# A change to a kernel

A Trainium2 kernel in raw Bass. Each change is traced through the code before it is run; then its result is given, and at the end why.

## The inputs

The reference program's inputs, by name, type and shape:

~~~text
x: float32 [8, 128, 512]
ctx_1024: float32 [8, 2048, 512]
L0_xattn_wq: float32 [512, 512]
L0_xattn_bq: float32 [512]
L0_xattn_wk: float32 [512, 512]
L0_xattn_bk: float32 [512]
L0_xattn_wv: float32 [512, 512]
L0_xattn_bv: float32 [512]
L0_xattn_wo: float32 [512, 512]
L0_xattn_bo: float32 [512]
L0_attn_Wq: float32 [1024, 512]
L0_attn_Wk: float32 [1024, 512]
L0_attn_Wv: float32 [1024, 512]
L0_attn_Wo: float32 [512, 1024]
L0_attn_lq1: float32 [16, 32]
L0_attn_lk1: float32 [16, 32]
L0_attn_lq2: float32 [16, 32]
L0_attn_lk2: float32 [16, 32]
L0_attn_rms_scale: float32 [64]
L0_ffn_gate_w: float32 [512, 8]
L0_ffn_gate_b: float32 [8]
L0_ffn_expert_w: float32 [8, 512, 512]
L0_ffn_expert_b: float32 [8, 512]
~~~

## The kernel

This version passes the check below. Parts that the changes do not touch are left out, as marked.

~~~python
from contextlib import ExitStack
import numpy as np
import concourse.bass as bass
from concourse import mybir
F32 = mybir.dt.float32
F32R = mybir.dt.float32r
BF16 = mybir.dt.bfloat16
ALU = mybir.AluOpType
ACT = mybir.ActivationFunctionType
AX = mybir.AxisListType
RMAX = bass.bass_isa.ReduceOp.max
P = 128
B = 8
D = 512
KD = D // P
KV = 2048
NB = KV // P
HD = 32
G = D // P
# ... lines 20 to 34 left out
def f32(ap):
    return ap.bitcast(F32)
def reached(engine, sem, count):
    if not isinstance(count, int) or count > 0:
        engine.wait_ge(sem, count)
# ... lines 40 to 44 left out
class Shared:
    def __init__(self, nc, ctx):
        def sem(name):
            return ctx.enter_context(nc.semaphore(name))
        self.ident = ctx.enter_context(nc.sbuf_tensor("ident", [P, P], F32))
        self.o_st = ctx.enter_context(nc.sbuf_tensor("b_o", [P, 2, P], F32))
        base = nc.sbuf_base
        ctx.enter_context(nc.sbuf_tensor("arena", [P, 2 * KD * KV], F32))
        side = nc.sbuf_base
        ctx.enter_context(nc.sbuf_tensor("side", [P, KD * KV], F32))
# ... lines 55 to 58 left out
        self.w_sb = [at(2 * QUARTER + (i + 1) * KD * D, f"w_sb{i}", KD, D) for i in range(3)]
        self.cT = [at(i * QUARTER, f"cT{i}", 2, KD, 512, dt=F32R) for i in range(2)]
        self.v = at(2 * QUARTER, "v_sb", NB * D)
        self.x1 = at(0, "x1", B, D)
        self.o_sb = at(QUARTER, "o_sb", G, B, P)
# ... lines 64 to 78 left out
        self.hi_done = sem("b_hi_done")
        self.split_done = sem("b_split_done")
# ... lines 81 to 84 left out
        self.raw_in = [sem(f"raw_in{i}") for i in range(2)]
        self.x_in = sem("x_in")
# ... lines 87 to 94 left out
class Norm:
    def __init__(self, nc, ctx, name, parts=((0, B),)):
        self.nc = nc
        self.parts = parts
# ... lines 99 to 104 left out
        self.step = ctx.enter_context(nc.semaphore(f"{name}_step"))
        self.root_ready = ctx.enter_context(nc.semaphore(f"{name}_root_ready"))
    def first_step(self, part):
        return sum(2 * (t1 - t0) + 6 for t0, t1 in self.parts[:part])
# ... lines 109 to 112 left out
    def vector(self, dve, part=0):
        nc = self.nc
        t0, t1 = self.parts[part]
        cols = slice(t0, t1)
        n = self.first_step(part)
        for t in range(t0, t1):
            n += 1
            dve.wait_ge(self.step, n)
            nc.vector.bn_aggr(self.mv[:, t, :], self.stats[:, t, :]).then_inc(self.step, 1)
        n += t1 - t0
        dve.wait_ge(self.step, n)
        nc.vector.tensor_scalar(self.veps[:, cols], self.mv[:, cols, 1], EPS, None, ALU.add).then_inc(self.step, 1)
        dve.wait_ge(self.root_ready, part + 1)
        nc.vector.reciprocal(self.rstd[:, cols], self.root[:, cols]).then_inc(self.step, 1)
        dve.wait_ge(self.step, n + 2)
        nc.vector.tensor_tensor(self.tmp[:, cols], self.rstd[:, cols], self.rstd[:, cols],
                                ALU.mult).then_inc(self.step, 1)
        dve.wait_ge(self.step, n + 3)
        nc.vector.tensor_tensor(self.tmp[:, cols], self.tmp[:, cols], self.veps[:, cols],
                                ALU.mult).then_inc(self.step, 1)
        dve.wait_ge(self.step, n + 4)
        nc.vector.tensor_scalar(self.tmp[:, cols], self.tmp[:, cols], -0.5, 1.5, ALU.mult,
                                ALU.add).then_inc(self.step, 1)
        dve.wait_ge(self.step, n + 5)
        nc.vector.tensor_tensor(self.rstd[:, cols], self.rstd[:, cols], self.tmp[:, cols],
                                ALU.mult).then_inc(self.step, 1)
    def done(self, dve, part=0):
        dve.wait_ge(self.step, self.first_step(part + 1))
    def scalar(self, act, part=0):
        t0, t1 = self.parts[part]
        act.wait_ge(self.step, self.first_step(part + 1) - 5)
        self.nc.scalar.activation(self.root[:, t0:t1], self.veps[:, t0:t1], ACT.Sqrt).then_inc(self.root_ready, 1)
    def apply(self, x, out, t):
        return self.nc.vector.tensor_scalar(out, x, self.mv[:, t, 0:1], self.rstd[:, t:t + 1],
                                            ALU.subtract, ALU.mult)
def key_place(b, g, c):
    return (g * 4 + c if b % 2 == 0 else c * 4 + g) * 512
# ... lines 150 to 161 stand in the diff
    with ExitStack() as ctx:
        def sb(name, shape, dt=F32):
            return ctx.enter_context(nc.sbuf_tensor(name, shape, dt))
        def sem(name):
            return ctx.enter_context(nc.semaphore(name))
        ident, w_sb, wkT, wvT, cT, v = shared.ident, shared.w_sb, shared.wkT, shared.wvT, shared.cT, shared.v
        cin_in = shared.cin_in
        bq = sb("a_bq", [P, KD])
        bk = sb("a_bk", [P, KD])
        wqT = [sb(f"a_wqT{i}", [P, KD, D], F32R) for i in range(2)]
        xT = [sb(f"a_xT{i}", [P, KD, TOK], F32R) for i in range(2)]
        q_st = sb("a_q", [P, 4, 512])
# ... lines 174 to 179 stand in the diff
        full = sem("a_full")
        w_hi = sem("a_w_hi")
        w_lo = sem("a_w_lo")
        x_hi = sem("a_x_hi")
        x_lo = sem("a_x_lo")
        normed = sem("a_normed")
        q_done = sem("a_q_done")
# ... lines 187 to 199 stand in the diff
        block = ctx.enter_context(nc.Block())
# ... lines 201 to 229 stand in the diff
                             q_st[:, n % 4, :].rearrange("p (b t) -> p b t", b=4)).then_inc(q_out[n % 4], 16)
# ... lines 231 to 236 stand in the diff
                count = counted(kind, i, j)
                if kind == "w":
                    pe.wait_ge(w_lo, count)
                elif kind == "c":
                    pe.wait_ge(shared.split_done, count)
                elif kind == "x":
                    pe.wait_ge(x_lo, count)
                elif kind == "k":
                    pe.wait_ge(shared.k_done, count)
                elif kind == "v":
                    pe.wait_ge(shared.v_done, count)
                else:
                    pe.wait_ge(q_done, count)
            pe.wait_ge(const, 2)
            for u, (kind, i, j) in enumerate(order):
                if u >= RING:
                    wait_evicted(*order[u - RING])
                out = bank[u % RING]
                if kind == "w":
                    if j == 0:
                        pe.wait_ge(w_in[i], 16)
                    for o in range(KD):
                        last = nc.tensor.transpose(out[:, o * P:(o + 1) * P], w_sb[i][:, o, j * P:(j + 1) * P],
                                                   ident[:, :])
                elif kind == "c":
                    h, kk = divmod(j, 2)
                    if kk == 0:
                        pe.wait_ge(cin_in[h], 16 * (i + 1))
                    for k in range(2):
                        for o in range(2):
                            last = nc.tensor.transpose(out[:, (2 * k + o) * P:(2 * k + o + 1) * P],
                                                       cin[:, h, o, (2 * kk + k) * P:(2 * kk + k + 1) * P], ident[:, :])
                elif kind == "x":
                    if j == 0:
                        pe.wait_ge(normed, 4 * i + 4)
                    for t in range(4):
                        last = nc.tensor.transpose(out[:, t * P:(t + 1) * P], xs[4 * i + t][:, j * P:(j + 1) * P],
                                                   ident[:, :])
                elif kind == "k":
                    if j == 0:
                        pe.wait_ge(w_lo, counted("w", 0, KD - 1))
                        pe.wait_ge(shared.split_done, counted("c", 0, 3))
                    for k in range(KD):
                        last = product(nc, out[:, :], [a[:, k, j * P:(j + 1) * P] for a in wkT],
                                       [a[:, 0, k, :] for a in cT], k == 0, k == KD - 1)
                elif kind == "v":
                    if j == 0:
                        pe.wait_ge(w_lo, counted("w", 1, KD - 1))
                    for k in range(KD):
                        last = product(nc, out[:, :], [a[:, 0, k, j * P:(j + 1) * P] for a in cT],
                                       [a[:, k, :] for a in wvT], k == 0, k == KD - 1)
                else:
                    if j == 0:
                        pe.wait_ge(w_lo, counted("w", 2, KD - 1))
                        pe.wait_ge(x_lo, counted("x", i, KD - 1))
                    for k in range(KD):
                        last = product(nc, out[:, :], [a[:, k, j * P:(j + 1) * P] for a in wqT],
                                       [a[:, k, i * 512:(i + 1) * 512] for a in xT], k == 0, k == KD - 1)
                last.then_inc(full, 1)
        @block.scalar
        def _(act):
# ... lines 298 to 305 stand in the diff
                    nc.scalar.activation(weights[i][1][0][:, j, :], out[:, :], ACT.Copy).then_inc(w_hi, 1)
                elif kind == "c":
                    nc.scalar.activation(context_place(cT[0], i, j), two(out), ACT.Copy).then_inc(shared.hi_done, 1)
                elif kind == "x":
                    nc.scalar.activation(xT[0][:, j, i * 512:(i + 1) * 512], out[:, :], ACT.Copy).then_inc(x_hi, 1)
                elif kind == "k":
                    at = key_place(0, j, 0)
                    nc.scalar.activation(kT[:, at:at + 512], out[:, :], ACT.Identity,
                                         bias=bk[:, j:j + 1]).then_inc(shared.k_done, 1)
                elif kind == "v":
                    nc.scalar.activation(v[:, j * D:(j + 1) * D], out[:, :], ACT.Copy).then_inc(shared.v_done, 1)
                else:
                    n = order_of["q"].index((kind, i, j))
                    if n >= 4:
                        act.wait_ge(q_out[n % 4], 16)
                    nc.scalar.activation(q_st[:, n % 4, :], out[:, :], ACT.Identity,
# ... lines 322 to 327 stand in the diff
                    norm.stats_of(xs[t], t)
            def applied(half):
# ... lines 330 to 346 stand in the diff
                    hi, lo = [a[:, j, :] for a in weights[i][1]]
                    dve.wait_ge(w_hi, count)
                    nc.vector.tensor_tensor(lo, out[:, :], f32(hi), ALU.subtract).then_inc(w_lo, 1)
                elif kind == "c":
                    hi, lo = [context_place(a, i, j) for a in cT]
                    dve.wait_ge(shared.hi_done, count)
                    nc.vector.tensor_tensor(lo, two(out), f32(hi), ALU.subtract).then_inc(shared.split_done, 1)
                elif kind == "x":
                    hi, lo = [a[:, j, i * 512:(i + 1) * 512] for a in xT]
                    dve.wait_ge(x_hi, count)
                    nc.vector.tensor_tensor(lo, out[:, :], f32(hi), ALU.subtract).then_inc(x_lo, 1)
def cross_attention(nc, x, ctx_in, w, q_d, o_d, cin, kT, shared):
    with ExitStack() as ctx:
        def sb(name, shape, dt=F32):
            return ctx.enter_context(nc.sbuf_tensor(name, shape, dt))
        def sem(name):
            return ctx.enter_context(nc.semaphore(name))
        SLOTS = B * G
        SLOT = 8
        CHUNK = 4
        BUFS = 7
        FIRST, LAST = SLOT, (SLOTS + 4) * SLOT + 3
        ADDS = 2 * CHUNK - 1
        MAXIMA = CHUNK * CHUNK
        TAIL = SLOTS - 4
        def steps(beat, first, every, count):
            n, r = divmod(beat - first, every)
            return n if r == 0 and 0 <= n < count else None
        def transposed(beat):
            n = steps(beat, -SLOT, 2, SLOTS * CHUNK)
            return None if n is None or n < 2 * CHUNK else divmod(n, CHUNK)
        def turned_next(beat):
            return transposed(beat + 2)
        def projected(beat):
            return divmod(beat, SLOT) if 0 <= beat < SLOTS * SLOT else None
# ... lines 382 to 406 left out
        after = [None] * BANKS
# ... lines 408 to 415 left out
        def value_places(b, t):
            c, i = divmod(t, CHUNK)
            first, step = ((t * D, P), (i * CHUNK * D + c * P, D), (c * D + i * P, CHUNK * D))[b % 3]
            return [first + g * step for g in range(G)]
        ident, cT, v = shared.ident, shared.cT, shared.v
        wkT, wvT = shared.wkT, shared.wvT
        ones = sb("b_ones", [P, HD])
        bk = sb("b_bk", [P, G])
        bv = sb("b_bv", [P, G])
# ... lines 425 to 432 left out
        oq = sb("b_oq", [P, P])
        o_st = shared.o_st
        work = [ctx.enter_context(nc.psum_tensor(f"b_work{i}", [P, 512], F32)) for i in range(BANKS)]
        psS = ctx.enter_context(nc.psum_tensor("b_psS", [P, HG, 512], F32))
        psO = ctx.enter_context(nc.psum_tensor("b_psO", [P, 512], F32))
        const = sem("b_const")
        turned = sem("b_turned")
        bias_in = sem("b_bias_in")
        q_in = [sem(f"b_q_in{i}") for i in range(3)]
        work_full = sem("b_work_full")
        hi_done, split_done, k_done, v_done = shared.hi_done, shared.split_done, shared.k_done, shared.v_done
        mx_done = sem("b_mx_done")
        s_moved = sem("b_s_moved")
        top_done = sem("b_top_done")
        spread_done = sem("b_spread_done")
        mb_done = sem("b_mb_done")
        s_full = sem("b_s_full")
        sub_done = sem("b_sub_done")
        exp_done = sem("b_exp_done")
        pv_done = sem("b_pv_done")
        sum_done = sem("b_sum_done")
        od_full = sem("b_od_full")
        rd_done = sem("b_rd_done")
        od_free = sem("b_od_free")
        o_done = sem("b_o_done")
        o_out = shared.o_out
        block = ctx.enter_context(nc.Block())
        @block.sync
        def _(sp):
            with nc.allow_non_contiguous_dma(reason="512 numbers"):
                sp.dma_start(bk[:, :], w["bk"].rearrange("(g p) -> p g", p=P)).then_inc(bias_in, 16)
                sp.dma_start(bv[:, :], w["bv"].rearrange("(g p) -> p g", p=P)).then_inc(bias_in, 16)
            for i in range(4):
                sp.wait_ge(shared.q_out[i], 32)
# ... lines 467 to 481 stand in the diff
                    load_queries(n // CHUNK + 3)
                n = normal_slot(beat - 1)
                if n is not None and n < SLOTS - 1:
                    b, g = divmod(n, G)
                    sp.wait_ge(o_done, n + 1)
                    sp.dma_start(o_d[g, b, :, :], o_st[:, n % 2, :]).then_inc(o_out[n % 2], 16)
                if beat == SLOTS * SLOT + 2:
                    sp.wait_ge(work_full, RING["V", SLOTS - 1, CHUNK - 1] + 1)
                    sp.dma_start(shared.wo, w["wo"].rearrange("(o p) d -> p o d", p=P)).then_inc(shared.wo_in, 16)
                    sp.dma_start(shared.x1, x.rearrange("b p d -> p b d")).then_inc(shared.x_in, 16)
                if n == SLOTS - 3:
                    for i in range(2):
                        sp.wait_ge(o_out[i], 16 * G * (B - 1) // 2)
                    for g in range(G):
                        sp.dma_start(shared.o_sb[:, g, 0:B - 1, :], o_d[g, 0:B - 1].rearrange("b p t -> p b t")
                                     ).then_inc(shared.o_in[0], 16)
                if n == SLOTS - 2:
                    for i in range(2):
                        sp.wait_ge(o_out[i], 16 * (SLOTS // 2 - i))
                    for g in range(G - 1):
                        sp.dma_start(shared.o_sb[:, g, B - 1, :], o_d[g, B - 1]).then_inc(shared.o_in[1], 16)
            sp.wait_ge(o_done, SLOTS)
            sp.dma_start(o_d[G - 1, B - 1, :, :], o_st[:, (SLOTS - 1) % 2, :]).then_inc(o_out[(SLOTS - 1) % 2], 16)
        @block.gpsimd
        def _(pool):
            nc.gpsimd.memset(ones[:, :], 1.0).then_inc(const, 1)
            def context_lo(p, k):
                pool.wait_ge(hi_done, p * CHUNK + k + 1)
                nc.gpsimd.tensor_tensor(cT[1][:, p % 2, k, :], cin[:, 1, k % 2, :], f32(cT[0][:, p % 2, k, :]),
                                        ALU.subtract).then_inc(split_done, 1)
            def sums(n):
                m, c = divmod(n, CHUNK)
                buf = n % BUFS
                pool.wait_ge(exp_done, n + 1)
# ... lines 516 to 530 left out
        def sums_of(n):
            m, c = divmod(n, CHUNK)
            return m * ADDS + 2 * c + 1
        @block.tensor
        def _(pe):
            pe.wait_ge(const, 1)
            def wait_evicted(unit):
                if unit is not None:
# ... lines 539 to 541 left out
                    elif kind == "V":
                        pe.wait_ge(v_done, m * CHUNK + n + 1)
                    elif kind == "M":
# ... lines 545 to 550 left out
            def keys(p, g):
                bank = bank_of(("K", p, g))
                if g == 0:
                    pe.wait_ge(split_done, (p + 1) * CHUNK)
                for k in range(KD):
                    last = product(nc, bank[:, :], [a[:, k, g * P:(g + 1) * P] for a in wkT],
                                   [a[:, p % 2, k, :] for a in cT], k == 0, k == KD - 1)
                last.then_inc(work_full, 1)
            def values(p, i):
                bank = bank_of(("V", p, i))
                for k in range(KD):
                    last = product(nc, bank[:, :], [a[:, p % 2, k, i * P:(i + 1) * P] for a in cT],
                                   [a[:, k, :] for a in wvT], k == 0, k == KD - 1)
                last.then_inc(work_full, 1)
            def keys_of(n):
                m, c = divmod(n, CHUNK)
                b, g = divmod(m, G)
                return m, c, key_place(b, g, c)
            def column_scores(n):
# ... lines 570 to 572 left out
                pe.wait_ge(k_done, (m // G * CHUNK + c) * CHUNK + m % G + 1)
# ... lines 574 to 580 left out
            def outputs(n):
                m, c = divmod(n, CHUNK)
                b, g = divmod(m, G)
# ... lines 584 to 614 left out
            def turn(kind, m, src, ready, count):
                bank = bank_of((kind, m, 0))
                pe.wait_ge(ready, count)
                for j in range(HG):
                    last = nc.tensor.transpose(bank[:, j * P:(j + 1) * P], src[:, j, :], ident[:, :])
                last.then_inc(work_full, 1)
            for beat in range(FIRST, LAST):
# ... lines 622 to 633 left out
                if (m := turned_slot(beat)) is not None:
                    turn("M", m, mx, mx_done, (m + 1) * MAXIMA)
                if (m := spread_slot(beat)) is not None:
                    turn("B", m, spread, spread_done, m + 1)
# ... lines 638 to 646 left out
        def _(act):
            act.wait_ge(bias_in, 32)
            for beat in range(FIRST, LAST):
                if beat > FIRST and (x0 := projected(beat - 1)) is not None:
                    p, u = x0
                    b, c = divmod(p, CHUNK)
                    if u < CHUNK:
                        i, bank = RING["K", p, u], work[BANK["K", p, u]]
                        act.wait_ge(work_full, i + 1)
                        if b:
                            act.wait_ge(s_full, ((b - 1) * G + c) * CHUNK + u + 1)
# ... lines 658 to 660 left out
                    else:
# ... lines 662 to 664 left out
                        if b:
                            act.wait_ge(pv_done, ((b - 1) * G + c) * CHUNK + u + 1)
                        at = value_places(b, c * CHUNK + u)
                        step = at[1] - at[0]
                        if step == P:
                            nc.scalar.activation(v[:, at[0]:at[0] + D], bank[:, :],
                                                 ACT.Copy).then_inc(v_done, 1)
                        else:
                            rows = v.rearrange("p (g r) -> p g r", r=step)
                            if step == D:
                                first = at[0] // D
                                out = rows[:, first:first + G, at[0] % D:at[0] % D + P]
                            else:
                                out = rows[:, :, at[0]:at[0] + P]
                            nc.scalar.activation(out, bank[:, :].rearrange("p (g r) -> p g r", g=G),
                                                 ACT.Copy).then_inc(v_done, 1)
                if (m := spread_slot(beat - 1)) is not None:
# ... lines 682 to 684 left out
                    nc.scalar.activation(mb[:, :], bank[:, :], ACT.Copy).then_inc(mb_done, 1)
                    if m == SLOTS - 1:
                        for k in range(KD):
                            act.wait_ge(shared.wo_full, k + 1)
                            nc.scalar.activation(shared.woT[0][:, k, :], psS[:, k, :], ACT.Copy).then_inc(shared.wo_hi, 1)
                if (x0 := transposed(beat)) is not None:
                    p, k = x0
                    act.wait_ge(turned, (p - 2) * CHUNK + k + 1)
                    nc.scalar.activation(cT[0][:, p % 2, k, :], cin[:, 1, k % 2, :], ACT.Copy).then_inc(hi_done, 1)
                if (m := spread_slot(beat)) is not None:
                    act.wait_ge(top_done, m + 1)
                    nc.scalar.activation(spread[:, :, :], top[:, m % 2, :].rearrange("p (j o) -> p j o", o=1)
                                         .broadcast_to([P, HG, P]), ACT.Copy).then_inc(spread_done, 1)
# ... lines 698 to 701 left out
                if (m := normal_slot(beat)) is not None:
                    g = m % G
# ... lines 704 to 708 left out
                if (n := move_step(beat)) is not None:
# ... lines 710 to 714 left out
                    nc.scalar.activation(s[:, n % BUFS, :, :].rearrange("p t (j q) -> p t j q", j=HG),
                                         psS[:, :, :].rearrange("p j (t q) -> p t j q", t=CHUNK),
                                         ACT.Copy).then_inc(s_moved, 1)
        @block.vector
        def _(dve):
            def context_turned(p, k):
                u = (p - 2) * CHUNK + k
                dve.wait_ge(shared.raw_in[k % 2], 16 * 4 * (u // 2 + 1))
                reached(dve, split_done, u - 2 + 2 * CHUNK + 1 if u >= 2 else 0)
                nc.vector.transpose(cin[:, 1, k % 2, :], cin[:, 0, k % 2, :]).then_inc(turned, 1)
            dve.wait_ge(bias_in, 32)
            context_turned(2, 0)
            for beat in range(FIRST, LAST):
                if (n := exp_step(beat)) is not None:
                    m, c = divmod(n, CHUNK)
# ... lines 730 to 732 left out
                    nc.vector.tensor_tensor(
                        s[:, n % BUFS, :, :], s[:, n % BUFS, :, :],
                        mb[:, :].rearrange("p (o n) -> p o n", o=1).broadcast_to([P, CHUNK, HG * P]),
                        ALU.subtract).then_inc(sub_done, 1)
# ... lines 737 to 742 left out
                if (m := normal_slot(beat)) is not None:
                    if m == SLOTS - 1:
                        for k in range(KD):
                            dve.wait_ge(shared.wo_hi, k + 1)
                            nc.vector.tensor_tensor(shared.woT[1][:, k, :], psS[:, k, :], f32(shared.woT[0][:, k, :]),
                                                    ALU.subtract).then_inc(shared.wo_lo, 1)
# ... lines 749 to 768 left out
def transpose_units(nc, pe, bank, ident, src, blocks, u, full, lo_done):
    for k in range(src.shape[2] // P):
        for o4 in range(blocks // 4):
# ... lines 772 to 776 left out
            last.then_inc(full, 1)
            u += 1
    return u
class SelfConstants:
    def __init__(self, nc, ctx):
        def sb(name, shape, dt=F32):
            return ctx.enter_context(nc.sbuf_tensor(name, shape, dt))
# ... lines 784 to 790 left out
def output_projection(nc, w, w_next, o_d, wn, consts, shared):
    with ExitStack() as ctx:
        def sb(name, shape, dt=F32):
            return ctx.enter_context(nc.sbuf_tensor(name, shape, dt))
        def sem(name):
            return ctx.enter_context(nc.semaphore(name))
        ident, o_sb, woT, x1, x1T = shared.ident, shared.o_sb, shared.woT, shared.x1, shared.x1T
        oT = [sb(f"c_oT{i}", [P, G, TOK], F32R) for i in range(2)]
# ... lines 799 to 818 left out
        full = sem("c_full")
        hi_done = sem("c_hi")
# ... lines 821 to 828 left out
        def _(sp):
            for i in range(2):
                sp.wait_ge(shared.o_out[i], 16 * G * B // 2)
            sp.dma_start(o_sb[:, G - 1, B - 1, :], o_d[G - 1, B - 1]).then_inc(shared.o_in[1], 16)
# ... lines 833 to 843 left out
        def _(pool):
            pool.wait_ge(b_in, 16)
            pool.wait_ge(shared.x_in, 16)
            pool.wait_ge(o_lo, len(batches) * G)
# ... lines 848 to 856 left out
        def _(pe):
            u = 0
            pe.wait_ge(shared.wo_lo, KD)
            for t in range(B):
                for i, (_, b0, _, _) in enumerate(batches):
                    if t == b0:
                        pe.wait_ge(o_lo, (i + 1) * G)
                reached(pe, lo_done, u - 3)
                for g in range(G):
                    last = product(nc, bank[u % 4][:, :], [a[:, g, t * P:(t + 1) * P] for a in oT],
                                   [a[:, g, :] for a in woT], g == 0, g == G - 1)
                last.then_inc(full, 1)
# ... lines 869 to 871 left out
            for half in range(2):
                pe.wait_ge(normed, 4 * half + 4)
                u = transpose_units(nc, pe, bank, ident[:, :], xn[:, 4 * half:4 * half + 4, :], 4, u, full, lo_done)
# ... lines 875 to 879 left out
        def _(act):
            for n, (u, (hi, _)) in enumerate(places()):
                if u == U_X:
                    for part, b0, b1, i in batches:
                        act.wait_ge(shared.o_in[i], 16 * G)
                        for g in range(G):
                            nc.scalar.activation(oT[0][:, g, part], o_sb[:, g, b0:b1, :].rearrange("p b t -> p (b t)"),
                                                 ACT.Copy).then_inc(o_hi, 1)
# ... lines 888 to 890 left out
                act.wait_ge(full, u + 1)
                nc.scalar.activation(hi, bank[u % 4][:, :], ACT.Copy).then_inc(hi_done, 1)
# ... lines 893 to 895 left out
        def _(dve):
            at = list(places())
            def lo(n):
                u, (hi, low) = at[n]
                dve.wait_ge(hi_done, n + 1)
                nc.vector.tensor_tensor(low, bank[u % 4][:, :], f32(hi), ALU.subtract).then_inc(lo_done, 1)
            for i, (part, b0, b1, _) in enumerate(batches):
                for g in range(G):
                    dve.wait_ge(o_hi, i * G + g + 1)
                    nc.vector.tensor_tensor(oT[1][:, g, part], o_sb[:, g, b0:b1, :].rearrange("p b t -> p (b t)"),
                                            f32(oT[0][:, g, part]), ALU.subtract).then_inc(o_lo, 1)
# ... lines 907 to 912 left out
            for t in range(B):
                dve.wait_ge(bo_ready, t + 1)
                dve.wait_ge(full, t + 1)
# ... lines 916 to 919 left out
                if t == 1:
                    dve.wait_ge(lam_exp, 1)
                    nc.vector.tensor_tensor(lam_d[:, :], lam_e[:, 1:2], lam_e[:, 0:1], ALU.subtract).then_inc(lam_step, 1)
# ... lines 923 to 925 left out
                if t == B // 2 - 1:
                    norm.vector(dve, 0)
                    norm.done(dve, 0)
# ... lines 929 to 932 left out
            norm.done(dve, 1)
# ... lines 934 to 946 left out
class SelfBuffers:
    def __init__(self, nc, ctx, wn_at, shared):
        base = nc.sbuf_base
        ctx.enter_context(nc.sbuf_tensor("wT", [P, 4 * KD * W2], F32))
# ... lines 951 to 960 left out
        self.on = at(7 * W2, "e_on", W2, origin=wn_at)
# ... lines 962 to 967 left out
def self_projections(nc, w, q2_d, k2_d, v2, wn, bufs, consts, shared):
    with ExitStack() as ctx:
        def sb(name, shape, dt=F32):
            return ctx.enter_context(nc.sbuf_tensor(name, shape, dt))
        def sem(name):
            return ctx.enter_context(nc.semaphore(name))
# ... lines 974 to 977 left out
        w_in = shared.wqk_in
        full = sem("d_full")
        hi_done = sem("d_hi")
        done = sem("d_done")
# ... lines 982 to 987 left out
        weights = (w["Wq"], w["Wk"], w["Wv"])
        @block.sync
        def _(sp):
            def load(i):
                sp.dma_start(wn[:, i % 2, :, :], weights[i].rearrange("(o p) d -> p o d", p=P)
                             ).then_inc(w_in[i % 2], 16)
            sp.dma_start(shared.Wo, w["Wo"].rearrange("(o p) d -> p o d", p=P)).then_inc(shared.Wo_in, 16)
            sp.wait_ge(full, U_KT)
            load(2)
            for n in range(2 * PU):
# ... lines 998 to 1000 left out
                sp.wait_ge(done, u + 1)
# ... lines 1002 to 1005 left out
            sp.wait_ge(full, U_V)
# ... lines 1007 to 1009 left out
        def _(pe):
            def weight(i, u):
                pe.wait_ge(w_in[i % 2], 16 * (i // 2 + 1))
                return transpose_units(nc, pe, bank, ident[:, :], wn[:, i % 2, :, :], KB, u, full, done)
            def heads(r, u, first):
                pe.wait_ge(done, first)
                for blk in range(KB):
                    for half in range(2):
                        pe.wait_ge(done, u - len(bank) + 1)
# ... lines 1019 to 1021 left out
                        last.then_inc(full, 1)
# ... lines 1023 to 1030 left out
            u = transpose_units(nc, pe, bank, ident[:, :], shared.Wo, KD, u, full, done)
            pe.wait_ge(done, U_K)
            for t in range(1):
                for half in range(2):
                    pe.wait_ge(done, u - len(bank) + 1)
# ... lines 1036 to 1038 left out
                    last.then_inc(full, 1)
                    u += 1
        def places():
            u = n = 0
            for kind, r in (("w", 0), ("w", 1), ("h", 0), ("w", 0), ("h", 1), ("o", 1)):
                for i in range(PU if kind == "h" else TU):
                    if kind == "o":
                        yield u, None, [a[:, i, :] for a in woT]
                    elif kind == "w":
# ... lines 1048 to 1053 left out
        def _(act):
            for u, n, place in places():
                if n is None:
                    act.wait_ge(full, u + 1)
                    nc.scalar.activation(place[0], bank[u % 8][:, :], ACT.Copy).then_inc(hi_done, 1)
        @block.vector
        def _(dve):
            split = 0
            for u, n, place in places():
                if n is None:
                    split += 1
                    dve.wait_ge(hi_done, split)
                    nc.vector.tensor_tensor(place[1], bank[u % 8][:, :], f32(place[0]), ALU.subtract).then_inc(done, 1)
                else:
                    dve.wait_ge(full, u + 1)
                    if n >= 4:
                        dve.wait_ge(st_out[n % 4], 16 * (n // 4))
                    if n < PU:
                        nc.vector.tensor_scalar(place, bank[u % 8][:, :], -SCALE, None, ALU.mult).then_inc(done, 1)
                    else:
                        nc.vector.tensor_copy(place, bank[u % 8][:, :]).then_inc(done, 1)
            for i in range(2):
                u = U_V + i
                dve.wait_ge(full, u + 1)
                nc.vector.tensor_copy(v2[:, i // 2, (i % 2) * 512:(i % 2 + 1) * 512],
                                      bank[u % 8][:, :]).then_inc(done, 1)
def differential_attention_and_experts(nc, w_next, out_d, q2_d, k2_d, v2, bufs, consts, shared, norm):
    with ExitStack() as ctx:
        def sb(name, shape, dt=F32):
            return ctx.enter_context(nc.sbuf_tensor(name, shape, dt))
        def sem(name):
            return ctx.enter_context(nc.semaphore(name))
# ... lines 1086 to 1089 left out
        k2, q2, woT, sm, o_sb, sq, on, oT = (bufs.k2, bufs.q2, bufs.woT, bufs.sm, bufs.o_sb, bufs.sq,
                                             bufs.on, bufs.oT)
# ... lines 1092 to 1107 left out
        w_hi = sem("e_w_hi")
        w_lo = sem("e_w_lo")
# ... lines 1110 to 1161 left out
        for e in range(NE):
            for t in range(B):
                units.append(("e", e, t))
# ... lines 1165 to 1187 left out
        def _(sp):
# ... lines 1189 to 1198 left out
            with nc.allow_non_contiguous_dma(reason="the gate's weights, 16 KB"):
# ... lines 1200 to 1213 left out
        def _(pool):
            def normed(b, hf, i, turned):
                pool.wait_ge(norm_step, b * 12 + (6 * hf - 12))
                if turned:
# ... lines 1218 to 1223 left out
            def root_of_mean(b, hf):
# ... lines 1225 to 1236 left out
                nc.gpsimd.tensor_tensor(nt[:, heads], three[:, heads], nt[:, heads], ALU.subtract).then_inc(norm_step, 1)
# ... lines 1238 to 1255 left out
            for e in range(1, NE):
                r = e % 2
                pool.wait_ge(expert_hi, e + 1)
                nc.gpsimd.tensor_tensor(ws[1][:, r, :, :], shared.experts[:, r, :, :], f32(ws[0][:, r, :, :]),
                                        ALU.subtract).then_inc(expert_lo[r], 1)
        @block.tensor
        def _(pe):
# ... lines 1263 to 1266 left out
            def scores(b, hf):
                pe.wait_ge(qk_in[hf], b * 32 + 32)
                for u in range(N):
                    for j in range(HG):
                        rows = slice(j * HD, (j + 1) * HD)
                        last = nc.tensor.matmul(psS[:, j, u, :], q2[rows, hf, u, :], k2[rows, hf, u, :],
# ... lines 1273 to 1280 left out
            def outputs(b, hf, turned):
                p = 1 - hf
                reached(pe, o_copied, b * 2 + (hf - 2))
                if turned:
                    pe.wait_ge(w_lo, b * 2 + (hf - 4))
# ... lines 1286 to 1303 left out
            def project(b, ks):
                if ks[0] % 4 == 0:
                    pe.wait_ge(w_lo, b * 2 + (ks[0] // 4 - 5))
# ... lines 1307 to 1314 left out
            def values(b, h, end):
                if h == 1:
                    pe.wait_ge(v_done[0], b + 1)
                elif end:
# ... lines 1319 to 1339 left out
            def experts():
                pe.wait_ge(expert_lo[0], 1)
                for n, (kind, e, t) in enumerate(units):
                    if (kind, e, t) == ("e", 0, 2):
                        pe.wait_ge(w_lo, 2 * B)
# ... lines 1345 to 1370 left out
                    else:
# ... lines 1372 to 1375 left out
                        rows = slice(t * 32, (t + 1) * 32)
                        nc.tensor.matmul(bank, gateT[rows, e, :], bias[rows, :], start=True,
# ... lines 1378 to 1412 left out
        def _(act):
            def batch(b, front, back, out, end):
                if not front and not back and out:
                    norm.scalar(act, 0)
                for hf in range(2):
                    def turned_maps(ago, i):
# ... lines 1419 to 1421 left out
                        nc.scalar.activation(aT[:, i, :, :], psA[:, :, :], ACT.Copy).then_inc(aT_done, 1)
# ... lines 1423 to 1436 left out
                    if values_left(b, front) and hf == 1:
                        act.wait_ge(v_full, b * 2 + 1)
                        nc.scalar.activation(v2[:, b + 1, half(0)], psW[:, :], ACT.Copy).then_inc(v_done[0], 1)
                    if front:
                        exponentials(1)
                    if out:
                        act.wait_ge(w_full, b * 2 + (hf - 3))
                        reached(act, y_full, b * 2 + (hf - 5))
                        nc.scalar.activation(oT[0][:, 4 * hf:4 * hf + 4, :].rearrange("p k t -> p (k t)"), psO[hf][:, :],
                                             ACT.Copy, scale=rs[:, 0:1]).then_inc(w_hi, 1)
                    if b == B + 1 and hf == 0:
                        act.wait_ge(v_full, 2 * (B - 1))
                        act.wait_ge(gate_in, 32)
                        nc.scalar.activation(gws[0][:, :, :], gw[:, :, :], ACT.Copy).then_inc(gw_hi, 1)
# ... lines 1451 to 1455 left out
                    if back if hf == 0 else front:
                        act.wait_ge(pv_done, b * 4 + 2 * hf)
                        reached(act, on_done, b * 2 + (hf - 2))
                        nc.scalar.activation(o_sb[:, half(1 - hf)], psO[1 - hf][:, :], ACT.Copy).then_inc(o_copied, 1)
                    if front:
                        turned_maps(0, 0)
            def inputs_hi(h, banks):
                for k in range(KD):
                    act.wait_ge(x_full, 4 * h + k + 1)
                    nc.scalar.activation(xT[0][:, k, half(h)], banks[k], ACT.Copy).then_inc(x_hi, 1)
            def gate_out(h, bank):
                act.wait_ge(zT_full, h + 1)
                nc.scalar.activation(zT[0:NE, half(h)], bank[0:NE, :], ACT.Copy).then_inc(zT_done, 1)
            def split_expert(e):
# ... lines 1470 to 1473 left out
                nc.scalar.activation(ws[0][:, r, :, :].rearrange("p k d -> p (k d)"),
                                     shared.experts[:, r, :, :].rearrange("p k d -> p (k d)"),
                                     ACT.Copy).then_inc(expert_hi, 1)
# ... lines 1477 to 1483 left out
            for e in range(2, NE):
                split_expert(e)
                if e == 3:
                    act.wait_ge(gateT_full, 1)
                    nc.scalar.activation(gateT[:, :, :].rearrange("p h t -> p (h t)"), psW[:, 0:2 * P],
                                         ACT.Copy).then_inc(gateT_done, 1)
        @block.vector
        def _(dve):
# ... lines 1492 to 1507 left out
            def batch(b, front, back, out, end):
                if not front and not back and out:
                    norm.vector(dve, 0)
                for hf in range(2):
                    if end if hf == 0 else out:
                        p = 1 - hf
                        dve.wait_ge(w_hi, b * 2 + (hf - 4))
                        nc.vector.scalar_tensor_tensor(
                            out=oT[1][:, 4 * p:4 * p + 4, :].rearrange("p k t -> p (k t)"), in0=psO[p][:, :],
                            scalar=rs[:, 0:1], in1=f32(oT[0][:, 4 * p:4 * p + 4, :]).rearrange("p k t -> p (k t)"),
                            op0=ALU.mult, op1=ALU.subtract).then_inc(w_lo, 1)
# ... lines 1519 to 1543 left out
                    if b == B + 1 and hf == 0:
                        norm.done(dve, 0)
# ... lines 1546 to 1548 left out
                        nc.vector.tensor_tensor(gws[1][:, :, :], gw[:, :, :], f32(gws[0][:, :, :]),
                                                ALU.subtract).then_inc(gw_lo, 1)
                    if b == B + 1 and hf == 1:
                        inputs_lo(0, flat)
                        dve.wait_ge(expert_hi, 1)
                        nc.vector.tensor_tensor(ws[1][:, 0, :, :], shared.experts[:, 0, :, :], f32(ws[0][:, 0, :, :]),
                                                ALU.subtract).then_inc(expert_lo[0], 1)
# ... lines 1556 to 1558 left out
            def inputs_lo(h, banks):
                for k in range(KD):
                    dve.wait_ge(x_hi, 4 * h + k + 1)
                    nc.vector.tensor_tensor(xT[1][:, k, half(h)], banks[k], f32(xT[0][:, k, half(h)]),
                                            ALU.subtract).then_inc(x_lo, 1)
# ... lines 1564 to 1568 left out
            norm.done(dve, 1)
# ... lines 1570 to 1582 left out
            nc.vector.tensor_tensor(z[:, :, :], z[:, :, :], over_experts(r1), ALU.subtract).then_inc(z_step, 1)
# ... lines 1584 to 1616 left out
def perceiver_layer(nc, x, ctx_in, wx, wa, wf, out):
    q_d = nc.dram_tensor("q_scratch", [G, B, P, P], F32).ap()
    o_d = nc.dram_tensor("o_scratch", [G, B, P, P], F32).ap()
    q2_d = nc.dram_tensor("q2_scratch", [B, 2, P, KB // 2, P], F32).ap()
    k2_d = nc.dram_tensor("k2_scratch", [B, 2, P, KB // 2, P], F32).ap()
    with ExitStack() as ctx:
        shared = Shared(nc, ctx)
        with ExitStack() as inner:
            cin = inner.enter_context(nc.sbuf_tensor("cin", [P, 2, 2, D], F32))
            kT = inner.enter_context(nc.sbuf_tensor("b_kT", [P, G * KV], F32))
            queries_and_first_chunk(nc, x, ctx_in, wx, q_d, cin, kT, shared)
            cross_attention(nc, x, ctx_in, wx, q_d, o_d, cin, kT, shared)
# ... lines 1629 to 1657 left out
~~~

## The check

Each version is built for the chip and then run in the instruction-level simulator with its race detector on. The run must end, and the outputs must be finite and agree with the reference within bounds. A version can fail by a data race, a semaphore race, a deadlock, NaN or inf, wrong values, a read of memory that it has not written, or a refusal by the build. The simulator fills memory that was never written with NaN and refuses most reads of bytes that still belong to an earlier tile.

## Change 1, to the kernel above

~~~diff
--- before.py
+++ after.py
@@ -150,12 +150,12 @@
 def context_place(a, p, n):
     h, kk = divmod(n, 2)
     return a[:, p % 2, 2 * kk:2 * kk + 2, h * 2 * P:(h + 1) * 2 * P]
-def load_blocks(sp, ctx_in, cin, raw_in, p, k):
-    rows = ctx_in[p // 4, (p % 4) * 512:(p % 4 + 1) * 512, k * P:(k + 1) * P]
+def load_blocks(sp, rows, out, done):
     blocks = rows.rearrange("(t j) (i c) -> i j t c", j=32, i=4)
     for i in range(4):
-        sp.dma_start(cin[32 * i:32 * i + 32, 0, k % 2, :].rearrange("j (t c) -> j t c", c=32),
-                     blocks[i]).then_inc(raw_in[k % 2], 16)
+        sp.dma_start(out[32 * i:32 * i + 32, :].rearrange("j (t c) -> j t c", c=32), blocks[i]).then_inc(done, 16)
+def chunk_columns(ctx_in, p, k):
+    return ctx_in[p // 4, (p % 4) * 512:(p % 4 + 1) * 512, k * P:(k + 1) * P]
 def two(ps):
     return ps[:, :].rearrange("p (k t) -> p k t", k=2)
 def queries_and_first_chunk(nc, x, ctx_in, w, q_d, cin, kT, shared):
@@ -174,6 +174,8 @@
         bank = [ctx.enter_context(nc.psum_tensor(f"a_ps{i}", [P, 512], F32)) for i in range(8)]
         norm = Norm(nc, ctx, "a_norm")
         const = sem("a_const")
+        block_in = [sem(f"a_block_in{n}") for n in range(3 * KD)]
+        turned = sem("a_turned")
         x_in = [sem(f"a_x_in{i}") for i in range(2)]
         b_in = sem("a_b_in")
         w_in = [sem(f"a_w_in{i}") for i in range(3)]
@@ -187,13 +189,14 @@
         q_out = shared.q_out
         weights = ((w["wk"], wkT), (w["wv"], wvT), (w["wq"], wqT))
         order = ([("w", 0, k) for k in range(KD)] + [("c", 0, n) for n in range(4)]
-                 + [("k", 0, 0), ("w", 1, 0), ("w", 1, 1), ("k", 0, 1), ("w", 1, 2), ("w", 1, 3),
-                    ("k", 0, 2), ("c", 1, 0), ("c", 1, 1), ("k", 0, 3), ("v", 0, 0), ("c", 1, 2), ("c", 1, 3),
-                    ("v", 0, 1), ("w", 2, 0), ("w", 2, 1), ("x", 0, 0), ("x", 0, 1), ("v", 0, 2),
-                    ("w", 2, 2), ("w", 2, 3), ("x", 0, 2), ("x", 0, 3), ("v", 0, 3),
+                 + [("k", 0, j) for j in range(G)] + [("v", 0, 0), ("v", 0, 1), ("x", 0, 0), ("x", 0, 1), ("v", 0, 2),
+                    ("x", 0, 2), ("x", 0, 3), ("v", 0, 3),
                     ("q", 0, 0), ("x", 1, 0), ("x", 1, 1), ("q", 0, 1), ("x", 1, 2), ("x", 1, 3),
                     ("q", 0, 2), ("q", 0, 3)] + [("q", 1, g) for g in range(G)])
         place = {u: i for i, u in enumerate(order)}
+        blocks = [("w", 1, k) for k in range(KD)] + [("w", 2, k) for k in range(KD)] + [("c", 1, k) for k in range(KD)]
+        ahead = {("k", 0, 2): blocks[0:2], ("k", 0, 3): blocks[2:4], ("v", 0, 2): blocks[4:6], ("v", 0, 3): blocks[6:8],
+                 ("q", 0, 1): blocks[8:10], ("q", 0, 2): blocks[10:12]}
         parts = kT[:, :].rearrange("p (g c d) -> p g c d", g=G, c=4)
         xs = [parts[:, t // 2, 1 + t % 2, :] for t in range(B)]
         RING = len(bank)
@@ -201,29 +204,43 @@
         def counted(kind, i, j):
             return order_of[kind].index((kind, i, j)) + 1
         order_of = {kind: [u for u in order if u[0] == kind] for kind in "wcxkvq"}
+        for kind, i, j in blocks:
+            order_of[kind].append((kind, i, j))
+        def turned_place(u):
+            return w_sb[0][:, blocks.index(u) % 4, :]
+        def split_place(a, u):
+            kind, i, j = u
+            return weights[i][1][a][:, j, :] if kind == "w" else cT[a][:, 1, j, :]
+        def block_place(u):
+            kind, i, j = u
+            return w_sb[i][:, j, :] if kind == "w" else cin[:, j // 2, j % 2, :]
         @block.sync
         def _(sp):
             def load_context(p, h):
                 sp.dma_start(cin[:, h, :, :], ctx_in[0, (2 * p + h) * 2 * P:(2 * p + h + 1) * 2 * P, :]
                              .rearrange("(o p) d -> p o d", p=P)).then_inc(cin_in[h], 16)
-            def load_weights(i):
-                sp.dma_start(w_sb[i], weights[i][0].rearrange("(o p) d -> p o d", p=P)).then_inc(w_in[i], 16)
-            load_weights(0)
+            def load_turned(u):
+                kind, i, j = u
+                rows = weights[i][0][:, j * P:(j + 1) * P] if kind == "w" else chunk_columns(ctx_in, 1, j)
+                load_blocks(sp, rows, block_place(u), block_in[blocks.index(u)])
+            sp.dma_start(w_sb[0], weights[0][0].rearrange("(o p) d -> p o d", p=P)).then_inc(w_in[0], 16)
             for h in range(2):
                 load_context(0, h)
-            load_weights(1)
+            for g in range(G):
+                sp.dma_start(parts[:, g, 1:3, :], x[2 * g:2 * g + 2].rearrange("b p d -> p b d")).then_inc(x_in[g // 2], 16)
+            for u in blocks[0:KD]:
+                load_turned(u)
             with nc.allow_non_contiguous_dma(reason="512 numbers"):
                 sp.dma_start(bk[:, :], w["bk"].rearrange("(g p) -> p g", p=P)).then_inc(b_in, 16)
                 sp.dma_start(bq[:, :], w["bq"].rearrange("(g p) -> p g", p=P)).then_inc(b_in, 16)
-            for g in range(G):
-                sp.dma_start(parts[:, g, 1:3, :], x[2 * g:2 * g + 2].rearrange("b p d -> p b d")).then_inc(x_in[g // 2], 16)
-            load_weights(2)
-            for h in range(2):
-                sp.wait_ge(full, place["c", 0, 2 * h + 1] + 1)
-                load_context(1, h)
-            sp.wait_ge(full, place["c", 1, 1] + 1)
+            for u in blocks[KD:2 * KD]:
+                load_turned(u)
+            sp.wait_ge(full, place["c", 0, 3] + 1)
+            for u in blocks[2 * KD:]:
+                load_turned(u)
             for k in range(2):
-                load_blocks(sp, ctx_in, cin, shared.raw_in, 2, k)
+                sp.wait_ge(turned, 2 * KD + k + 1)
+                load_blocks(sp, chunk_columns(ctx_in, 2, k), cin[:, 0, k, :], shared.raw_in[k])
             for n, (_, half, g) in enumerate(order_of["q"]):
                 sp.wait_ge(q_done, n + 1)
                 sp.dma_start(q_d[g, 4 * half:4 * half + 4].rearrange("b p t -> p b t"),
@@ -231,6 +248,11 @@
         @block.gpsimd
         def _(pool):
             make_identity(nc, pool, ident, const)
+            for u in blocks:
+                kind, done, count = (("w", w_lo, w_hi), ("c", shared.split_done, shared.hi_done))[u[0] == "c"]
+                pool.wait_ge(count, counted(*u))
+                nc.gpsimd.tensor_tensor(split_place(1, u), turned_place(u), f32(split_place(0, u)),
+                                        ALU.subtract).then_inc(done, 1)
         @block.tensor
         def _(pe):
             def wait_evicted(kind, i, j):
@@ -298,8 +320,12 @@
             for u, (kind, i, j) in enumerate(order):
                 if (kind, i, j) == ("k", 0, 0):
                     act.wait_ge(b_in, 32)
-                if (kind, i, j) == ("c", 1, 2):
+                if (kind, i, j) == ("k", 0, 1):
                     norm.scalar(act)
+                for t in ahead.get((kind, i, j), ()):
+                    act.wait_ge(turned, blocks.index(t) + 1)
+                    nc.scalar.activation(split_place(0, t), turned_place(t),
+                                         ACT.Copy).then_inc(w_hi if t[0] == "w" else shared.hi_done, 1)
                 act.wait_ge(full, u + 1)
                 out = bank[u % RING]
                 if kind == "w":
@@ -322,6 +348,13 @@
                                          bias=bq[:, j:j + 1]).then_inc(q_done, 1)
         @block.vector
         def _(dve):
+            def turn(u):
+                n = blocks.index(u)
+                dve.wait_ge(block_in[n], 16 * 4)
+                if n >= 4:
+                    kind, i, j = blocks[n - 4]
+                    dve.wait_ge(w_lo if kind == "w" else shared.split_done, counted(kind, i, j))
+                nc.vector.transpose(turned_place(u), block_place(u)).then_inc(turned, 1)
             def statistics(half):
                 dve.wait_ge(x_in[half], 32)
                 for t in range(4 * half, 4 * half + 4):
@@ -330,17 +363,21 @@
                 for t in range(4 * half, 4 * half + 4):
                     norm.apply(xs[t], xs[t], t).then_inc(normed, 1)
             for u, (kind, i, j) in enumerate(order):
-                if (kind, i, j) == ("w", 1, 2):
+                if (kind, i, j) == ("k", 0, 0):
                     statistics(0)
-                elif (kind, i, j) == ("c", 1, 0):
                     statistics(1)
-                elif (kind, i, j) == ("c", 1, 2):
                     norm.vector(dve)
                     norm.done(dve)
-                elif (kind, i, j) == ("w", 2, 0):
+                    for t in blocks[0:KD]:
+                        turn(t)
                     applied(0)
-                elif (kind, i, j) == ("w", 2, 2):
+                elif (kind, i, j) == ("v", 0, 1):
                     applied(1)
+                    for t in blocks[KD:2 * KD]:
+                        turn(t)
+                elif (kind, i, j) == ("q", 0, 0):
+                    for t in blocks[2 * KD:]:
+                        turn(t)
                 count = counted(kind, i, j)
                 out = bank[u % RING]
                 if kind == "w":
@@ -467,15 +504,17 @@
             def load_queries(n):
                 b, g = divmod(n, G)
                 sp.dma_start(q[:, n % 3, :], q_d[g, b]).then_inc(q_in[n % 3], 16)
+            def load_chunk(p, k):
+                load_blocks(sp, chunk_columns(ctx_in, p, k), cin[:, 0, k % 2, :], shared.raw_in[k % 2])
             for n in range(3):
                 load_queries(n)
             sp.wait_ge(turned, 1)
-            load_blocks(sp, ctx_in, cin, shared.raw_in, 2, 2)
+            load_chunk(2, 2)
             for beat in range(FIRST, LAST):
                 if (x0 := turned_next(beat - 1)) is not None and x0[0] * CHUNK + x0[1] + 2 < SLOTS * CHUNK:
                     u = x0[0] * CHUNK + x0[1]
                     sp.wait_ge(turned, u - 2 * CHUNK + 1)
-                    load_blocks(sp, ctx_in, cin, shared.raw_in, *divmod(u + 2, CHUNK))
+                    load_chunk(*divmod(u + 2, CHUNK))
                 n = score_step(beat - 1)
                 if n is not None and n % CHUNK == CHUNK - 1 and n // CHUNK + 3 < SLOTS:
                     sp.wait_ge(s_full, n + 1)
~~~

### Trace

1. The diff, hunk by hunk.
 - `load_blocks` takes rows, a destination and a semaphore; `chunk_columns` is new.
 - New semaphores `block_in[0..11]` and `turned`.
 - `order` loses w1, w2 and c1; `blocks` lists those 12 units; `ahead` hangs them on ACT units.
 - `order_of` gains the blocks; new place helpers use `w_sb[0]`, `w_sb[1]`, `w_sb[2]`, `wvT`, `wqT`, `cT[..][:, 1]`, `cin`.
 - The SP queue is reordered, with one wait left on `full` and new waits on `turned`.
 - Pool gets 12 subtractions that increment `w_lo` or `split_done`.
 - ACT moves `norm.scalar` to k01 and adds copies.
 - DVE gets `turn`, and its statistics move to k00.
 - Cross attention calls `load_chunk` in place of the old form.

2. Layout. For w1 unit j, `rows` is [512,128], viewed with t=16, j=32, i=4, c=32. The DMA puts rows[32t+j, 32i+c] at partition 32i+j, column 32t+c. The Trainium skill says the Vector transpose works on 32×32 blocks, so the result at (32i+c, 32t+j) is rows[32t+j, 32i+c]. That is partition = column of the weight block, free = weight row. The removed PE path gave out[d, o*128+r] = w[o*128+r, j*128+d]: the same. For c1, `ctx_in[0, 512:1024, kP:]` gives `cT[:, 1, k, token]`, which agrees with `context_place` over all its n. The values are equal.

3. Counts. `order_of["w"]` becomes w0 (1..4), w1 (5..8), w2 (9..12); "c" is c0 (1..4), c1 (5..8). ACT copies in the order of `ahead`, which is the order of `blocks`: w1, w2, c1. Pool follows the same list. v00 waits for 8 on `w_lo`, q00 for 12, and cross attention's `keys(1,0)` for 8 on `split_done`. All totals are as the later phase expects, including `hi_done` ending at 8 before p=2 takes 9.

4. Can two engines' increments of `w_lo` meet one wait? DVE makes 1..4, Pool 5..12. Pool's fifth needs `w_hi` ≥ 5, an ACT copy that waited for `turned` ≥ 1, and DVE issues that turn after its four w0 splits. Vector is a strict FIFO by the Trainium skill's TensorE page; between the splits and the turn, DVE also waits through the norm: `root_ready` comes from ACT, which passed k00, whose PE product waited for `w_lo` ≥ 4. So 1..4 are observed before Pool begins. For `split_done` the same k00 wait on 4 precedes c1. No ambiguity is left.

5. Is `w_sb[0]` free when reused as the turned ring? Before turn(0), DVE waited for `w_hi` 4, and ACT for `full` of w03, so PE's reads are over. Turn(4) waits for `w_lo` 5, which Pool raises after reading slot 0 and after ACT's copy of it (`w_hi` 5). Turn(8) waits for `w_lo` 9, turn(11) for 12. Both readers are covered each time.

6. Does `v` overlap it? `v` starts at 2*QUARTER and the first chunk writes j=0..3, columns 0..2047. `w_sb[0]` begins one KD*D = 2048 further. Disjoint. In cross attention the next values go to column 2048 (t=4), after PE's keys waited for `split_done` 8, hence after Pool's last read of `w_sb[0]`.

7. Deadlock, units 8 to 15. DVE at k00 needs `x_in` 32 per half: two loads each, issued with no wait ahead. `norm.vector` needs `root_ready`; ACT gives it at k01 after evicting k00, whose product needs only w0 and c0. The scalar wait is 22−5=17 = 8 stats + 8 aggregates + veps. Then turns 0..3, then applied(0). ACT at k02 waits for `turned` 1, 2 and at k03 for 3, 4; neither needs anything of PE beyond k. Pool raises `w_lo` to 8; v00 runs. DVE at v01 does applied(1) and turns 4..7, needing `w_lo` 5..8: available. x00 needs `normed` 4. No cycle.

8. Units 16 to 31. ACT at v02 waits for `turned` 5, 6, at v03 for 7, 8; DVE did those before x00. Pool reaches 12, q00 goes. DVE's turns 8..11 stand before x10 and need `w_lo` 9..12 plus the c1 loads. Those loads wait for `full` 8 (c03), long met. ACT at q01 waits for `turned` 9 and 10, after x10 and x11; at q02 for 11 and 12. SP waits for `turned` 9 and 10 before storing queries; ACT first depends on `q_out` at n=4, after both. It terminates.

9. `cin` hazards. c1 loads fill all four `cin` quarters after the eighth `full`, so PE's c0 reads have ended. Block 8+k lies in `cin[:, 0, k, :]` for k=0,1; the chunk 2 load there waits for `turned` 9+k, exactly that read. Blocks 10 and 11 lie in `cin[:, 1, 0]` and `[1, 1]`; the later writer is DVE's own `context_turned`, behind them in its FIFO. Is FIFO enough? For u=0 only a `raw_in` wait stands in the printed code, but turn(10) raised `turned` 11, ACT waited on it at q02, and DVE's later `x_hi` waits do not reach q02. The Vector page says a next instruction does not start until the pipe empties unless not held; here whole ops (x12, x13 splits) stand between the older reads and the write. Likely closed.

10. Raw blocks: each `block_in[n]` takes four DMAs of 16, and the wait is 64, the full count. w1 goes to `w_sb[1]`, w2 to `w_sb[2]`; nothing else writes them there. x lands in kT places c=1,2; k evictions write c=0.

11. Legality. Pool reads only SBUF (`w_sb[0]`, the hi half) and writes SBUF f32r, as `context_lo` does with the same kinds. The DMAs run 32 contiguous fp32. Banks: `u-8` pairs k00 with w00, v00 with c00, x00 with c02, each under its own counter; no removed unit is looked up in `place`, whose one remaining use is c03. Thirteen semaphores are new.

12. Cross attention: `load_chunk(2,2)` goes to `cin[:, 0, 0]` with `raw_in[0]`, the old target; `divmod(u+2, CHUNK)` unpacks as before.

13. Weighing: every removed wait has a counterpart. The riskiest access is the reuse of `w_sb[0]` by `turn`, closed by `dve.wait_ge(w_lo if kind == "w" else shared.split_done, counted(kind, i, j))`. The two-engine increments of `w_lo` come next, ordered through k00. The forecast is a pass.

Verdict before the run: it passes the check (chance of passing: 85 in 100).

### Result

The version passed the check. It also gave the right result on a Trainium2 chip.

## Why change 1 passed

A near version failed with a semaphore race:

~~~text
SemaphoreRace: DVE (I-660) waits for semaphore $129 a_block_in >= 320, which can be met by SP (I-104) (incremented it to 272), SP (I-105) (incremented it to 288), SP (I-106) (incremented it to 304), SP (I-107) (incremented it to 320) and also by SP (I-133) (incremented it to 720), SP (I-134) (incremented it to 736), SP (I-135) (incremented it to 752), SP (I-136) (incremented it to 768): on hardware the wait may pass after either.
~~~

From that version to this one:

~~~diff
--- before.py
+++ after.py
@@ -175,5 +175,5 @@
         norm = Norm(nc, ctx, "a_norm")
         const = sem("a_const")
-        block_in = sem("a_block_in")
+        block_in = [sem(f"a_block_in{n}") for n in range(3 * KD)]
         turned = sem("a_turned")
         x_in = [sem(f"a_x_in{i}") for i in range(2)]
@@ -208,5 +208,5 @@
             order_of[kind].append((kind, i, j))
         def turned_place(u):
-            return q_st[:, blocks.index(u) % 4, :]
+            return w_sb[0][:, blocks.index(u) % 4, :]
         def split_place(a, u):
             kind, i, j = u
@@ -223,5 +223,5 @@
                 kind, i, j = u
                 rows = weights[i][0][:, j * P:(j + 1) * P] if kind == "w" else chunk_columns(ctx_in, 1, j)
-                load_blocks(sp, rows, block_place(u), block_in)
+                load_blocks(sp, rows, block_place(u), block_in[blocks.index(u)])
             sp.dma_start(w_sb[0], weights[0][0].rearrange("(o p) d -> p o d", p=P)).then_inc(w_in[0], 16)
             for h in range(2):
@@ -351,5 +351,5 @@
             def turn(u):
                 n = blocks.index(u)
-                dve.wait_ge(block_in, 16 * 4 * (n + 1))
+                dve.wait_ge(block_in[n], 16 * 4)
                 if n >= 4:
                     kind, i, j = blocks[n - 4]
~~~

The easiest thing to break is the signal that a raw block has landed. SP issues the `w2` loads with no wait between them. It then waits only on `full` for `("c", 0, 3)` before issuing the four `c1` blocks, so nothing orders those loads after the `w2` ones have landed.

In the near version all 48 DMAs raise one `block_in`. The wait `16 * 4 * (n + 1)` equals 320 at n = 4, block `("w", 2, 0)`. The message names the intended increments (272 to 320) and also those ending at 720 to 768, which are block n = 11, `("c", 1, 3)`. Later blocks may supply the count while block 4 is still incomplete, and DVE would then transpose bytes that have not landed.

Now `load_blocks(sp, rows, block_place(u), block_in[blocks.index(u)])` gives each block its own semaphore, and `dve.wait_ge(block_in[n], 16 * 4)` can be met only by that block's four DMAs, all of them.

The message states the rule. The Trainium skill's DMA page agrees: completion is not FIFO per issuing engine, and the page advises one semaphore per in-flight slot. The near version on a chip: not run.

The trace in hindsight. The forecast was right. Step 10 decided it: "takes four DMAs of 16, and the wait is 64, the full count". It never asked what a shared count would do, and step 13 ranked the reuse of `w_sb[0]` as riskier.

Step 9 is false in "For u=0 only a raw_in wait stands in the printed code". `dve.wait_ge(bias_in, 32)` stands before `context_turned(2, 0)`. SP issues those bias loads after waiting for `q_done` 8, which ACT reaches only after waiting for `turned` 12. That chain orders the write after turns 10 and 11, without leaning on the pipe emptying.

The pass settles, for the checker, the doubt of step 4 about DVE and Pool both raising `w_lo`.

To carry over. When a change adds several DMA loads that can be in flight together, check that each wait on a load's semaphore can be met only by the increments it is meant to count, every other increment being ordered after the wait or after those counted, since issue order on one queue does not order completions.
